# A change to a kernel

A Trainium2 kernel in raw Bass. Each change is traced through the code before it is run; then its result is given, and at the end why.

## The inputs

From the reference program:

~~~python
kernel_name = 'mk_audio_tower_d1_tok_audfeat4096_r4_b67b80'
~~~

The reference program's inputs, by name, type and shape:

~~~text
x: float32 [32, 256, 256]
L0_tok_W_proj: float32 [1024, 1024]
L0_tok_b_proj: float32 [1024]
L0_tok_ln_g: float32 [1024]
L0_tok_ln_b: float32 [1024]
L0_tok_W_wgen: float32 [1024, 40]
L0_tok_b_wgen: float32 [40]
L0_tok_W_ff: float32 [1024, 1024]
L0_tok_b_ff: float32 [1024]
L0_attn_w_qkv: float32 [1536, 1024]
L0_attn_b_qkv: float32 [1536]
L0_attn_w_o: float32 [1024, 512]
L0_attn_b_o: float32 [1024]
L0_ffn_up: float32 [16, 64, 256]
L0_ffn_down: float32 [16, 256, 64]
L0_ffn_perm: int32 [1024]
~~~

## The kernel

This version passes the check below. Parts that the changes do not touch are left out, as marked.

~~~python
import concourse.bass as bass
from concourse import mybir
from contextlib import ExitStack
BATCH, FRAMES, CHANNELS, STRIDE = 32, 256, 256, 4
SEQ = FRAMES // STRIDE
D = CHANNELS * STRIDE
TOKENS = BATCH * SEQ
P = 128
KB = D // P
N = 512
CH = TOKENS // N
TILES = N // P
TAPS, CONV_HEADS = 5, 8
LOGITS = TAPS * CONV_HEADS
PART = 512
HEAD = 64
PAIRS = PART // P
# ... lines 18 to 25 left out
UNITS = TILES * CONV_HEADS
def audio_tower(nc, x_t, w_proj, w_ff, w_gen, w_qkv_t, w_o_t, up, down, vecs, b_gen, perm, *outs):
# ... lines 28 to 31 left out
    vals_s = nc.dram_tensor("vals_s", [CH, P, PAIRS * N], F32, kind="Internal").ap()
# ... lines 33 to 36 left out
    with ctx:
# ... lines 38 to 42 left out
        KIB = 1024
        R1, R2, CONST = 0, 64 * KIB, 128 * KIB
        STAGE = CONST + 7 * KIB
        LNT = STAGE + 8 * KIB
# ... lines 47 to 59 left out
        smax = place("smax", [P, 2, TILES], F32, CONST + 4992)
        ssum = place("ssum", [P, 2, TILES], F32, CONST + 5056)
# ... lines 62 to 70 left out
        rstd = place("rstd", [P, N], F32, LNT + 8 * KIB)
# ... lines 72 to 100 left out
        dc = place("dc", [P, KB, N], F32, R1)
        v_h = place("v_h", [P, TILES, PART], F32R, R1 + 16 * KIB)
        v_l = place("v_l", [P, TILES, PART], F32R, R1 + 24 * KIB)
# ... lines 104 to 117 left out
        wo_h = place("wo_h", [P, PAIRS, D], F32R, R2)
        wo_l = place("wo_l", [P, PAIRS, D], F32R, R2 + 16 * KIB)
        vs_h = place("vs_h", [P, PAIRS, N], F32R, R1)
        vs_l = place("vs_l", [P, PAIRS, N], F32R, R1 + 8 * KIB)
        vs = place("vs", [P, PAIRS, N], F32, E + 16 * KIB)
# ... lines 123 to 149 left out
        ln_pool, ln_mean, ln_d, ln_sq, ln_var, ln_std, ln_rstd = (
            sem(s) for s in ("ln_pool", "ln_mean", "ln_d", "ln_sq", "ln_var", "ln_std", "ln_rstd"))
# ... lines 152 to 155 left out
        sm5, exp5, skewed, band_ld = (sem(s) for s in ("sm5", "exp5", "skewed", "band_ld"))
# ... lines 157 to 162 left out
        c_ld, xc_sc, xc_hi, xc_lo, xc_used = (sem(s) for s in ("c_ld", "xc_sc", "xc_hi", "xc_lo", "xc_used"))
        v_mm, v_hi, v_lo, qk_mm, qk_hi, qk_lo = (
            sem(s) for s in ("v_mm", "v_hi", "v_lo", "qk_mm", "qk_hi", "qk_lo"))
        s_mm, s_masked, s_max, s_sub, s_exp, s_sum, s_rec, s_norm = (
            sem(s) for s in ("s_mm", "s_masked", "s_max", "s_sub", "s_exp", "s_sum", "s_rec", "s_norm"))
        pt_mm, pt_hi, pt_lo, pv_mm, vo_ev, vo_st = (
            sem(s) for s in ("pt_mm", "pt_hi", "pt_lo", "pv_mm", "vo_ev", "vo_st"))
# ... lines 170 to 177 left out
        def since(e, s, c, per, k):
            if isinstance(c, int):
                if c * per + k > 0:
                    e.wait_ge(s, c * per + k)
            else:
                e.wait_ge(s, c * per + k)
        def chunks(e, first, last, body):
            body(first)
            if last - first > 1:
                with e.Fori(first + 1, last) as c:
# ... lines 188 to 193 left out
        def weight_units():
            units = []
            for half in range(2):
                for k in range(KB):
                    cols = slice(half * N, half * N + N)
                    units.append((w_proj[k * P:(k + 1) * P, cols], wp_h[:, k, cols], wp_l[:, k, cols], "v"))
            for half in range(2):
                for k in range(KB):
                    cols = slice(half * N, half * N + N)
                    units.append((w_ff[k * P:(k + 1) * P, cols], wf_h[:, k, cols], wf_l[:, k, cols], "g"))
            for k in range(KB):
                units.append((w_qkv_t[k * P:(k + 1) * P, 2 * PART:3 * PART], wv_h[:, k, :], wv_l[:, k, :], "v"))
            for k in range(KB):
                for col, h, l, who in ((0, wq_h, wq_l, "g"), (1, wk_h, wk_l, "v")):
                    units.append((w_qkv_t[k * P:(k + 1) * P, col * PART:(col + 1) * PART],
                                  h[:, k, :], l[:, k, :], who))
            for half in range(2):
                for k in range(PAIRS):
                    cols = slice(half * N, half * N + N)
                    units.append((w_o_t[k * P:(k + 1) * P, cols], wo_h[:, k, cols], wo_l[:, k, cols], "g"))
            for k in range(0, KB, 2):
                src = up[2 * k:2 * k + 4].rearrange("(a s) d m -> (s d) a m", s=2)
                units.append((src, up_h[:, k:k + 2, :], up_l[:, k:k + 2, :], "g"))
            for head in range(0, FF_HEADS, 4):
                src = down[head:head + 4].rearrange("h (b p) d -> p h b d", p=P)
                sl = slice(2 * head, 2 * head + 8)
                units.append((src, dn_h[:, sl, :], dn_l[:, sl, :], "g"))
            return units
        units = weight_units()
        U_PROJ, U_FF, U_V, U_QK, U_O, U_UP, U_DN, U_END = 0, 16, 32, 40, 56, 64, 68, 72
        lo_before = [[sum(1 for u in units[:n] if u[3] == who) for n in range(len(units) + 1)] for who in "vg"]
        def wait_units(e, upto):
            if lo_before[0][upto]:
                e.wait_ge(w_lo_v, lo_before[0][upto])
            if lo_before[1][upto]:
                e.wait_ge(w_lo_g, lo_before[1][upto])
        def unit_load(e, u):
            if u >= 4:
                who = 0 if units[u - 4][3] == "v" else 1
                e.wait_ge((w_lo_v, w_lo_g)[who], lo_before[who][u - 3])
            src = units[u][0]
# ... lines 235 to 249 left out
        def unit_views(u):
            st = stage[:, u % 4, :]
            if u < U_UP:
                return [(st, units[u][1], units[u][2])]
            if u < U_DN:
                return [(st.rearrange("p (a m) -> p a m", a=2), units[u][1], units[u][2])]
            v4 = st.rearrange("p (a s b d) -> p a s b d", a=2, s=2, b=2)
            out_views = []
            for s in range(2):
                h, l = (t.rearrange("p (a s b) (c d) -> p a s b c d", a=2, s=2, c=2)[:, :, s, :, s, :]
                        for t in (units[u][1], units[u][2]))
                out_views.append((v4[:, :, s], h, l))
            return out_views
        def unit_hi(act, u):
            act.wait_ge(stage_ld[u % 4], slot_count(u))
            for i, (st, h, _) in enumerate(unit_views(u)):
                ins = act.activation(h, st, ACT.Copy)
            ins.then_inc(w_hi, 1)
        def unit_lo(e, u):
            e.wait_ge(w_hi, u + 1)
            e.wait_ge(stage_ld[u % 4], slot_count(u))
            s = w_lo_v if units[u][3] == "v" else w_lo_g
            for i, (st, h, l) in enumerate(unit_views(u)):
                ins = e.tensor_tensor(l, st, h.bitcast(F32), ALU.subtract)
            ins.then_inc(s, 1)
# ... lines 275 to 284 left out
        def ln_mean_pe(pe, L):
            since(pe, ln_pool, L, 14, 7)
            since(pe, ln_std, L - 1, 1, 1)
# ... lines 288 to 292 left out
        def ln_square_act(act, L, k, d):
# ... lines 294 to 296 left out
            act.activation(sq[:, k % 2, :], d, ACT.Square).then_inc(ln_sq, 1)
        def ln_var_pool(g, L):
            for k in range(1, KB):
                since(g, ln_sq, L, 8, k + 1)
# ... lines 301 to 305 left out
        def ln_var_pe(pe, L):
            since(pe, ln_pool, L, 14, 14)
            since(pe, ln_d, L, 8, 8)
            pe.matmul(bank[LN_BANK][:, :], mean_w[:, :], vacc[:, :], start=True, stop=True).then_inc(ln_var, 1)
        def ln_std_act(act, L, last_scale):
            since(act, ln_var, L, 1, 1)
            last_scale(act)
            act.activation(rstd[:, :], bank[LN_BANK][:, :], ACT.Sqrt, bias=eps[:, 0:1]).then_inc(ln_std, 1)
        def ln_rstd_dve(v, L):
            since(v, ln_std, L, 1, 1)
            v.reciprocal(rstd[:, :], rstd[:, :]).then_inc(ln_rstd, 1)
            since(v, ln_rstd, L, 1, 1)
# ... lines 318 to 332 left out
        def stat_square_act(act, L, k):
            since(act, ln_d, L, 8, k + 1)
            act.activation(sq[:, k % 2, :], sq[:, k % 2, :], ACT.Square).then_inc(ln_sq, 1)
# ... lines 336 to 342 left out
        def stat_std_act(act, L, b=LN_BANK):
            since(act, ln_var, L, 1, 1)
            act.activation(rstd[:, :], bank[b][:, :], ACT.Sqrt, bias=eps[:, 0:1]).then_inc(ln_std, 1)
        def stat_recip_dve(v, L):
            since(v, ln_std, L, 1, 1)
            v.reciprocal(rstd[:, :], rstd[:, :]).then_inc(ln_rstd, 1)
        block = ctx.enter_context(nc.Block())
        @block.sync
        def _(sp):
# ... lines 352 to 368 left out
            def stat_store(S, i):
# ... lines 370 to 372 left out
                else:
                    sp.wait_ge(ln_rstd, S + 1 if S < CH else S + CH + 1)
                    sp.dma_start(stat_s[S, 1:2, :], rstd[0:1, :]).then_inc(st_st, 16)
# ... lines 376 to 379 left out
            def b_load(n):
                if n == 0:
                    sp.wait_ge(band_zeroed, 16)
                elif n == 1:
# ... lines 384 to 393 left out
            def band_skew(n):
                sp.wait_ge(sm5, n * 7 + 7)
                sp.wait_ge(band_zeroed, 16)
                if n > 0:
                    sp.wait_ge(band_ld, 16 * n)
# ... lines 399 to 401 left out
            def band_load(n):
# ... lines 403 to 409 left out
                sp.dma_start(dst[:, :, :], src.rearrange("u (t n) -> t u n", t=P)).then_inc(band_ld, 16)
# ... lines 411 to 425 left out
            for u in range(U_FF + 4, U_V):
# ... lines 427 to 432 left out
            def ff_store(c, m):
                sp.wait_ge(ff_add, 8 * c + m + 1)
                sp.dma_start(h1_s[c, :, m * N:(m + 1) * N], fo[:, m % 2, :]).then_inc(fo_st[m % 2], 16)
            def c_load(n):
                if n == 0:
                    sp.wait_ge(yr_hi, KB * CH)
                else:
                    sp.wait_ge(xc_lo, n * KB)
                for i in range(2):
                    sp.wait_ge(fo_st[i], 16 * 4 * (n + 1))
                sp.dma_start(dc[:, :, :], h1_s[n]).then_inc(c_ld, 16)
            for c in range(CH):
                res_load(c, 0)
                res_load(c, 1)
                if c + 2 < CH:
                    b_load(c + 2)
                if c == CH - 1:
                    for u in range(U_V, U_V + 4):
                        unit_load(sp, u)
                for m in range(KB):
# ... lines 453 to 461 stand in the diff
                unit_load(sp, u)
            def vs_load(c):
                if c == 0:
                    sp.wait_ge(qk_mm, 8 * CH)
                else:
                    sp.wait_ge(vs_lo, 4 * c)
                sp.wait_ge(vo_st, 16 * 4 * (c + 1))
                sp.dma_start(vs[:, :, :], vals_s[c]).then_inc(vs_ld, 16)
            def h2_load(c):
                if c == 0:
                    sp.wait_ge(qk_mm, 8 * CH)
                elif c == 1:
                    sp.wait_ge(pv_mm, 8 * CH)
                else:
                    sp.wait_ge(ln_d, 8 * (2 * CH + c - 1))
                for g in range(2):
                    if c >= 2:
                        sp.wait_ge(o_st[c % 2][g], 16 * (c // 2))
                    sp.dma_start(h2[c % 2][:, 4 * g:4 * g + 4, :], h1_s[c, :, g * 4 * N:(g + 1) * 4 * N])\
                      .then_inc(o_ld[c % 2][g], 16)
# ... lines 482 to 494 stand in the diff
                        if m == 1:
                            vs_load(0)
                            h2_load(0)
            for u in range(U_UP, U_END):
                unit_load(sp, u)
            h2_load(1)
            def d_stat_load(n):
                sp.wait_ge(st_st, 32 * (CH + n + 1))
                if n > 0:
                    sp.wait_ge(xd_sc, 8 * n)
                sp.dma_start(mtd[:, :], stat_s[CH + n, 0].partition_broadcast(P)).then_inc(d_ld, 16)
                sp.dma_start(rtd[:, :], stat_s[CH + n, 1].partition_broadcast(P)).then_inc(d_ld, 16)
            for c in range(CH):
                if c + 1 < CH:
                    vs_load(c + 1)
                if c > 0:
                    stat_store(CH + c - 1, 0)
                for g in range(2):
                    sp.wait_ge(o_ev, 8 * c + 4 * g + 4)
                    sp.dma_start(h2_s[c][g * 4 * P:(g + 1) * 4 * P, :].rearrange("(k p) n -> p k n", p=P),
# ... lines 515 to 528 left out
        def _(g):
# ... lines 530 to 560 left out
            for u in range(U_FF, U_V):
                unit_lo(g, u)
            def b_add(c, m):
                since(g, ff_ev, c, 8, m + 1)
                since(g, res_ld[m % 2], c, 64, 16 * (m // 2 + 1))
                g.tensor_tensor(fo[:, m % 2, :], fo[:, m % 2, :], res[:, m % 2, :], ALU.add).then_inc(ff_add, 1)
            def c_sum(n):
                since(g, c_ld, n, 16, 16)
                ln_sum_pool(g, n + CH, lambda k: dc[:, k, :])
            with g.Fori(0, CH - 2) as c:
                for m in range(KB):
                    b_add(c, m)
            for m in range(6):
                b_add(CH - 2, m)
            c_sum(0)
            for m in range(6, KB):
                b_add(CH - 2, m)
            ln_var_pool(g, CH)
            for m in range(KB):
                b_add(CH - 1, m)
            for u in range(U_V, U_O):
                if units[u][3] == "g":
                    unit_lo(g, u)
# ... lines 584 to 589 stand in the diff
            g.wait_ge(pv_mm, 8 * CH)
            g.memset(dn_h[:, :, :].bitcast(F32), 0.0).then_inc(dn_zero, 1)
            g.memset(dn_l[:, :, :].bitcast(F32), 0.0).then_inc(dn_zero, 1)
            g.wait_ge(dn_zero, 2)
            for u in range(U_UP, U_END):
                unit_lo(g, u)
            def o_sum(c):
                for k in range(1, KB):
                    g.wait_ge(o_ev, 8 * c + k + 1)
                    stat_sum_pool(g, 2 * CH + c, k, lambda i: h2[c % 2][:, i, :])
            def gather(n):
                for half in range(2):
                    g.wait_ge(o_st[n % 2][half], 16 * (n // 2 + 1))
                if n == 1:
                    g.wait_ge(o_mm, 8 * CH)
                if n >= 2:
                    g.wait_ge(d_st, 16 * KB * (n - 1))
                for k in range(KB):
                    g.indirect_dma_start(out=hg[:, hg_block(n) + k, :], out_offset=None, in_=h2_s[n],
                                         in_offset=bass.IndirectOffsetOnAxis(ap=rows[:, k:k + 1], axis=0))\
                     .then_inc(g_ld, 16)
# ... lines 611 to 631 left out
        def _(act):
# ... lines 633 to 637 left out
            for k in range(KB):
                unit_hi(act, U_PROJ + k)
                a_high(0, k)
            for k in range(KB):
                unit_hi(act, U_PROJ + KB + k)
# ... lines 643 to 651 left out
            def a_step(c):
                if not (isinstance(c, int) and c == 0):
# ... lines 654 to 657 left out
                if not (isinstance(c, int) and c == 0):
# ... lines 659 to 669 left out
            def y_base(n, k):
# ... lines 671 to 673 left out
                src, dst = (db0, yb0) if isinstance(n, int) and n == 0 else (db, yb)
                act.activation(dst[:, k, :], src[:, k, :], ACT.Identity,
                               bias=vec[:, LN_B + k:LN_B + k + 1]).then_inc(y_b, 1)
            def y_high(n, k):
                since(act, yr_used, n, 8, k - 1)
                src = db0 if isinstance(n, int) and n == 0 else db
# ... lines 680 to 720 left out
            for u in range(U_FF, U_FF + 4):
                unit_hi(act, u)
# ... lines 723 to 732 left out
            for u in range(U_FF + 4, U_FF + 8):
                unit_hi(act, u)
            stat_std_act(act, LAST)
            def c_squares(n):
                for k in range(KB):
                    ln_square_act(act, n + CH, k, dc[:, k, :])
            def c_std(n):
                if isinstance(n, int) and n == 0:
                    last = lambda e: e.wait_ge(st_st, 32 * CH)
                else:
                    last = lambda e: since(e, xc_sc, n - 1, 8, 8)
                ln_std_act(act, n + CH, last)
            def xc_high(n, k):
                since(act, xc_sc, n, 8, k + 1)
                released(act, n - 1, k, KB, xc_used, qk_mm)
                act.activation(xc_h[:, k, :], dc[:, k, :], ACT.Copy).then_inc(xc_hi, 1)
            def b_step(c, ahead):
                first = isinstance(c, int) and c == 0
                for k in range(KB if ahead else 0):
                    y_base(c + 1, k)
                    y_high(c + 1, k)
                    if first:
                        unit_hi(act, U_FF + 8 + k)
                if ahead:
                    gate_logits(c + 1)
                else:
                    c_squares(0)
                ff_relu(c, 0)
                if first:
                    act.wait_ge(st_st, 32 * CH)
                ff_relu(c, 1)
                if ahead:
                    gate_exp(c + 1)
                ff_relu(c, 2)
                if not ahead:
                    c_std(0)
# ... lines 769 to 772 left out
                for h in range(CONV_HEADS + 1):
                    if ahead and h < CONV_HEADS:
# ... lines 775 to 777 left out
                    if ahead and h > 0:
# ... lines 779 to 782 left out
            def c_softmax_exp(c, m):
                for j in range(2):
                    since(act, s_sub, c, 8, 2 * m + j + 1)
                    act.activation(pr[:, j, :], pr[:, j, :], ACT.Exp).then_inc(s_exp, 1)
            def c_qk(c, m):
                for i, b0 in ((0, B_Q), (1, B_K)):
                    since(act, qk_mm, c, 8, 2 * m + i + 1)
                    if i == 0:
                        since(act, s_mm, c, 8, 2 * m)
                    act.activation(qk_h[:, i, :], bank[i][:, :], ACT.Identity,
                                   bias=vec[:, b0 + m:b0 + m + 1]).then_inc(qk_hi, 1)
            def c_pt(c, m):
                for j in range(2):
                    since(act, pt_mm, c, 8, 2 * m + j + 1)
                    since(act, pv_mm, c, 8, 2 * m + j - 1)
                    act.activation(pt_h[:, j, :], bank[PT_BANK[j]][:, :], ACT.Copy).then_inc(pt_hi, 1)
            def c_vals(c, m):
                for j in range(2):
                    rowsj = slice(HEAD * j, HEAD * j + HEAD)
                    since(act, pv_mm, c, 8, 2 * m + j + 1)
                    if j == 0:
                        since(act, vo_st, c, 64, 16 * m)
                    act.activation(vo[rowsj, :], bank[7][rowsj, :], ACT.Identity,
# ... lines 806 to 837 stand in the diff
                c_qk(c, 3)
                c_vals(c, 1)
                if not ahead:
# ... lines 841 to 852 stand in the diff
                    since(act, vs_ld, c, 16, 16)
                    released(act, c - 1, k, PAIRS, vs_used, o_mm)
                    act.activation(vs_h[:, k, :], vs[:, k, :], ACT.Copy).then_inc(vs_hi, 1)
            chunks(act, 0, CH - 1, lambda c: c_step(c, True))
            c_step(CH - 1, False)
            vs_high(0, range(PAIRS))
            act.wait_ge(dn_zero, 2)
            for u in range(U_UP, U_END):
                unit_hi(act, u)
            def xd_high(n, k):
                since(act, xd_sc, n, 8, k + 1)
                since(act, up_mm, n - 1, 32, 4 * k + 4)
                act.activation(xd_h[:, k, :], dd[:, k, :], ACT.Copy).then_inc(xd_hi, 1)
            for c in range(CH):
                if c > 0:
                    L = 2 * CH + c - 1
                    if c == 1:
                        act.wait_ge(vo_st, 64 * CH)
                    stat_copy_act(act, L, CH + c - 1)
                    for k in range(KB):
                        stat_square_act(act, L, k)
                if c + 1 < CH:
                    vs_high(c + 1, range(PAIRS - 1))
                if c > 0:
                    stat_std_act(act, L, VAR_BANK)
                if c + 1 < CH:
                    vs_high(c + 1, [PAIRS - 1])
# ... lines 880 to 891 left out
            def d_step(c, ahead):
                first = isinstance(c, int) and c == 0
                for a in range(KB):
                    gelus(c, a)
                    if first:
# ... lines 897 to 901 left out
                    if ahead:
                        for k in XD_SPLIT.get(a, ()):
                            xd_high(c + 1, k)
                if first:
# ... lines 906 to 909 left out
        def _(v):
# ... lines 911 to 914 left out
            for k in range(KB):
                unit_lo(v, U_PROJ + k)
                a_low(0, k)
            for k in range(KB):
                unit_lo(v, U_PROJ + KB + k)
# ... lines 920 to 931 left out
            def y_center(n, k):
                if k == 0:
                    since(v, b_ld, n, 48, 48)
                t = db0 if isinstance(n, int) and n == 0 else db
                v.tensor_tensor(t[:, k, :], t[:, k, :], mt[:, :], ALU.subtract).then_inc(y_cent, 1)
            def y_scale(n, k):
                since(v, y_cent, n, 8, k + 1)
                t = db0 if isinstance(n, int) and n == 0 else db
                v.scalar_tensor_tensor(out=t[:, k, :], in0=t[:, k, :], scalar=vec[:, LN_G + k:LN_G + k + 1],
                                       in1=rt[:, :], op0=ALU.mult, op1=ALU.mult).then_inc(y_scaled, 1)
# ... lines 942 to 946 left out
            def y_low(n, k):
                since(v, y_b, n, 8, k + 1)
                since(v, yr_hi, n, 8, k + 1)
                src = yb0 if isinstance(n, int) and n == 0 else yb
                v.tensor_tensor(yr_l[:, k % 2, :], src[:, k, :], yr_h[:, k % 2, :].bitcast(F32),
                                ALU.subtract).then_inc(yr_lo, 1)
            def gates(n):
# ... lines 954 to 956 left out
                v.tensor_tensor(lg5[:, :, :].rearrange("p (t h) k -> p t (h k)", t=TILES),
                                bank[gate_turn_bank(n)][:, 0:TILES * LOGITS].rearrange("p (t n) -> p t n", t=TILES),
                                bgen[:, :].unsqueeze(1).to_broadcast([P, TILES, LOGITS]),
# ... lines 960 to 968 left out
                v.reciprocal(su5[:, :], su5[:, :]).then_inc(sm5, 1)
                v.tensor_tensor(wk5[:, :, :], lg5[:, :, :], valid[:, :].unsqueeze(1).to_broadcast(per),
                                ALU.mult).then_inc(sm5, 1)
                since(v, sm5, n, 7, 6)
                v.tensor_tensor(wk5[:, :, :], wk5[:, :, :], su5[:, :].unsqueeze(2).to_broadcast(per),
                                ALU.mult).then_inc(sm5, 1)
# ... lines 975 to 999 left out
                if h < CONV_HEADS:
                    turn_low(0, h)
                if h > 0:
                    stat_center_dve(v, LAST, LAST, h - 1, ho[:, h - 1, :])
                    conv_low(0, h - 1)
            y_prep(1)
            stat_recip_dve(v, LAST)
            def b_step(c, ahead):
                for k in range(KB):
                    y_low(c + 1, k)
                gates(c + 1)
                if ahead:
                    y_prep(c + 2)
                for h in range(CONV_HEADS + 1):
                    if h < CONV_HEADS:
                        turn_low(c + 1, h)
                    if h > 0:
                        conv_low(c + 1, h - 1)
            chunks(v, 0, CH - 2, lambda c: b_step(c, True))
            b_step(CH - 2, False)
# ... lines 1020 to 1028 stand in the diff
                since(v, xc_hi, n, 8, k + 1)
                since(v, xc_sc, n, 8, k + 1)
                v.tensor_tensor(xc_l[:, k, :], dc[:, k, :], xc_h[:, k, :].bitcast(F32),
                                ALU.subtract).then_inc(xc_lo, 1)
            def c_qk(c, m):
                for i, b0 in ((0, B_Q), (1, B_K)):
                    since(v, qk_hi, c, 8, 2 * m + i + 1)
                    v.scalar_tensor_tensor(out=qk_l[:, i, :], in0=bank[i][:, :],
                                           scalar=vec[:, b0 + m:b0 + m + 1], in1=qk_h[:, i, :].bitcast(F32),
                                           op0=ALU.add, op1=ALU.subtract).then_inc(qk_lo, 1)
            def c_softmax_in(c, m):
                for j in range(2):
                    i = 2 * m + j + 1
                    S = bank[4 + j]
                    view = S[:, :].rearrange("p (t n) -> p t n", t=TILES)
                    since(v, s_mm, c, 8, i)
                    v.memset(smax[:, j, :], 0.0)
                    v.copy_predicated(view, masked[:, :].unsqueeze(1).to_broadcast([P, TILES, P]),
                                      negs[:, :].unsqueeze(1).to_broadcast([P, TILES, P])).then_inc(s_masked, 1)
                    since(v, s_masked, c, 8, i)
                    v.tensor_reduce(smax[:, j, :], view, AX.X, ALU.max).then_inc(s_max, 1)
                    since(v, s_max, c, 8, i)
                    since(v, pt_mm, c, 8, i - 2)
                    v.tensor_tensor(pr[:, j, :].rearrange("p (t n) -> p t n", t=TILES), view,
                                    smax[:, j, :].unsqueeze(2).to_broadcast([P, TILES, P]),
                                    ALU.subtract).then_inc(s_sub, 1)
            def c_softmax_out(c, m):
                for j in range(2):
                    i = 2 * m + j + 1
                    view = pr[:, j, :].rearrange("p (t n) -> p t n", t=TILES)
                    since(v, s_exp, c, 8, i)
                    v.tensor_reduce(ssum[:, j, :], view, AX.X, ALU.add).then_inc(s_sum, 1)
                    since(v, s_sum, c, 8, i)
                    v.reciprocal(ssum[:, j, :], ssum[:, j, :]).then_inc(s_rec, 1)
                    since(v, s_rec, c, 8, i)
                    v.tensor_tensor(view, view, ssum[:, j, :].unsqueeze(2).to_broadcast([P, TILES, P]),
                                    ALU.mult).then_inc(s_norm, 1)
            def c_pt(c, m):
                for j in range(2):
                    since(v, pt_hi, c, 8, 2 * m + j + 1)
# ... lines 1069 to 1110 stand in the diff
            def o_low(c, ks):
                for k in ks:
                    since(v, vs_hi, c, 4, k + 1)
                    v.tensor_tensor(vs_l[:, k, :], vs[:, k, :], vs_h[:, k, :].bitcast(F32),
                                    ALU.subtract).then_inc(vs_lo, 1)
            def o_evac(c, ms):
                for m in ms:
                    v.wait_ge(o_ld[c % 2][m // 4], 16 * (c // 2 + 1))
                    v.wait_ge(o_mm, 8 * c + m + 1)
                    v.scalar_tensor_tensor(out=h2[c % 2][:, m, :], in0=bank[m][:, :],
                                           scalar=vec[:, B_O + m:B_O + m + 1], in1=h2[c % 2][:, m, :],
                                           op0=ALU.add, op1=ALU.add).then_inc(o_ev, 1)
            def o_center(c, ks):
                for k in ks:
                    stat_center_dve(v, 2 * CH + c, CH + c, k, h2[c % 2][:, k, :])
            def d_prep(n, ks):
                for k in ks:
                    if k == 0:
                        since(v, g_ld, n, 16 * KB, 16 * KB)
                        since(v, d_ld, n, 32, 32)
                    since(v, xd_lo, n - 1, 8, k + 1)
                    since(v, xd_hi, n - 1, 8, k + 1)
                    if isinstance(n, int):
# ... lines 1134 to 1137 left out
                for k in ks:
                    since(v, d_cent, n, 8, k + 1)
                    v.tensor_tensor(dd[:, k, :], dd[:, k, :], rtd[:, :], ALU.mult).then_inc(xd_sc, 1)
# ... lines 1141 to 1145 left out
            o_low(0, range(PAIRS))
            for c in range(CH):
# ... lines 1148 to 1153 left out
                if c + 1 < CH:
                    o_low(c + 1, range(PAIRS - 1))
# ... lines 1156 to 1158 left out
                if c + 1 < CH:
                    o_low(c + 1, [PAIRS - 1])
# ... lines 1161 to 1166 left out
            def d_add(c, a):
                since(v, g_used, c, 32, 4 * a + 4)
                if isinstance(c, int):
# ... lines 1170 to 1173 left out
            def d_step(c, ahead):
                first = isinstance(c, int) and c == 0
                for a in range(KB):
# ... lines 1177 to 1182 left out
                    elif not first:
                        d_add(c - 1, KB - 1)
                    if first:
# ... lines 1186 to 1188 left out
                    if ahead:
# ... lines 1190 to 1192 left out
                if first:
# ... lines 1194 to 1198 left out
        def _(pe):
            def a_group(c, g, k):
                ms = A_GROUPS[g]
                if k == 0:
                    since(pe, a_ev, c - 1, 8, ms[-1] + 1)
                    if g == 2:
                        since(pe, ln_std, c - 1, 1, 1)
                if g == 0:
                    since(pe, a_lo, c, 8, k + 1)
                if isinstance(c, int) and c == 0 and g < 2:
# ... lines 1209 to 1217 left out
            def a_step(c):
                later = not (isinstance(c, int) and c == 0)
                for g in range(3):
                    for k in range(KB):
                        a_group(c, g, k)
                        if later and (g, k) == (0, 2):
                            if isinstance(c, int):
# ... lines 1225 to 1227 left out
                        if later and (g, k) == (1, 1):
# ... lines 1229 to 1233 left out
            def gate_block(n, k):
                since(pe, yr_lo, n, 8, k + 1)
                if k == 0:
                    if isinstance(n, int) and n < 2:
# ... lines 1238 to 1243 left out
            def gate_turn(n):
                for t in range(TILES):
# ... lines 1246 to 1248 left out
            def turn(n, h):
                first = isinstance(n, int) and n == 0
                if h == 0:
                    since(pe, y_b, n, 8, 8)
                    if first:
                        pe.wait_ge(sm5, 1)
                if h < 2 and not first:
# ... lines 1256 to 1258 left out
                y, b = (yb0, band0) if first else (yb, band)
                for t in range(TILES):
# ... lines 1261 to 1263 left out
                if h == 0:
                    since(pe, band_ld, n, 16, 16)
                if h >= 2:
                    since(pe, ar_lo, n, 8, h - 1)
                for t in range(TILES):
# ... lines 1269 to 1271 left out
            def conv(n, h):
# ... lines 1273 to 1278 left out
                for t in range(TILES):
# ... lines 1280 to 1283 left out
            def ff_group(c, g, k):
# ... lines 1285 to 1287 left out
                if isinstance(c, int) and c == 0 and g < 2:
# ... lines 1289 to 1295 left out
            def b_step(c, ahead):
                first = isinstance(c, int) and c == 0
                gates = GATES_AT[first]
                for i in range(2 * KB):
                    if not ahead and i == 1:
                        pe.wait_ge(ff_ev, 8 * (CH - 1))
                        ln_mean_pe(pe, CH)
                    if not ahead and i == 9:
                        ln_var_pe(pe, CH)
                    if ahead and i == TURN_AFTER[first]:
                        since(pe, lg_ev, c + 1, 1, 1)
                    ff_group(c, i // KB, i % KB)
                    if ahead:
                        for j in gates.get(i, ()):
                            gate_block(c + 1, j)
                    if ahead and i == TURN_AFTER[first]:
                        gate_turn(c + 1)
                if ahead:
                    turn(c + 1, 0)
                    since(pe, sm5, c + 1, 7, 1)
                if isinstance(c, int) and c == 0:
                    pe.wait_ge(ln_std, CH)
                elif ahead:
                    since(pe, ff_ev, c - 1, 8, 8)
                else:
                    pe.wait_ge(ln_std, CH + 1)
                for k in range(KB):
                    ff_group(c, 2, k)
                    if ahead:
# ... lines 1325 to 1331 left out
                if k == 2:
                    pe.wait_ge(a_ev, 8 * LAST)
                    stat_mean_pe(pe, LAST - 1)
            for k in range(KB):
                a_group(LAST, 1, k)
                gate_block(0, k)
                if k == 1:
                    stat_var_pe(pe, LAST - 1, LAST - 1)
            pe.wait_ge(lg_ev, 1)
            for k in range(KB):
                a_group(LAST, 2, k)
                if k == 1:
                    pe.wait_ge(a_ev, 8 * LAST + 1)
                    gate_turn(0)
            pe.wait_ge(a_ev, 8 * CH)
            turn(0, 0)
            stat_mean_pe(pe, LAST)
            for h in range(CONV_HEADS):
                if h + 1 < CONV_HEADS:
                    turn(0, h + 1)
                conv(0, h)
# ... lines 1353 to 1381 stand in the diff
                        if k == KB - 1:
# ... lines 1383 to 1388 stand in the diff
                    since(pe, s_sub, c, 8, 2 * m + j - 1)
                    r = slice(HEAD * j, HEAD * j + HEAD)
                    for t in range(TILES):
                        cols = slice(t * P, (t + 1) * P)
                        mm = split3(pe, bank[4 + j][:, cols], (qk_h[r, 0, cols], qk_l[r, 0, cols]),
                                    (qk_h[r, 1, cols], qk_l[r, 1, cols]), True, True)
                    mm.then_inc(s_mm, 1)
            def c_turn(c, m):
                for j in range(2):
                    since(pe, s_norm, c, 8, 2 * m + j + 1)
                    if m == 0 and j == 0:
                        since(pe, v_lo, c, 4, 4)
                    since(pe, pt_lo, c, 8, 2 * m + j - 1)
                    for t in range(TILES):
                        cols = slice(t * P, (t + 1) * P)
                        mm = pe.transpose(bank[PT_BANK[j]][:, cols], pr[:, j, cols], ident[:, :])
                    mm.then_inc(pt_mm, 1)
            def c_mix(c, m):
                for j in range(2):
                    since(pe, pt_lo, c, 8, 2 * m + j + 1)
                    since(pe, vo_ev, c, 8, 2 * m + j)
                    since(pe, v_lo, c, 4, 4)
                    for t in range(TILES):
                        cols = slice(t * P, (t + 1) * P)
                        pair = slice(m * P, (m + 1) * P)
                        mm = split3(pe, bank[7][:, cols], (v_h[:, t, pair], v_l[:, t, pair]),
# ... lines 1415 to 1443 stand in the diff
                    wait_units(pe, U_O + PAIRS * g + k + 1)
                if k == 0 and c > 0:
                    pe.wait_ge(o_ev, 8 * (c - 1) + ms[-1] + 1)
                if k == 0 and g == 1 and c > 1:
                    pe.wait_ge(ln_std, 2 * CH + c - 1)
                if k == 0 and g == 2 and c > 0:
                    pe.wait_ge(st_copied, CH + c)
                if g == 0:
                    since(pe, vs_lo, c, 4, k + 1)
                for m in ms:
                    cols = slice(m * P, (m + 1) * P)
                    mm = split3(pe, bank[m][:, :], (wo_h[:, k, cols], wo_l[:, k, cols]),
                                (vs_h[:, k, :], vs_l[:, k, :]), k == 0, k == PAIRS - 1)
                    if k == PAIRS - 1:
                        mm.then_inc(o_mm, 1)
                if g == 2 and k < PAIRS - 1:
                    mm.then_inc(vs_used, 1)
            pe.wait_ge(vo_ev, 8 * CH)
            for c in range(CH):
                for g in range(3):
                    for k in range(PAIRS):
# ... lines 1465 to 1488 left out
            def d_step(c, ahead):
                for a in range(KB):
                    for i in range(FFB):
                        if a + 1 < KB:
                            ff_up(c, a + 1, i)
                        elif ahead:
                            ff_up(c + 1, 0, i)
                        ff_down(c, a, i)
                    if isinstance(c, int) and c == 0 and a == 0:
                        stat_mean_pe(pe, 3 * CH - 1)
                if isinstance(c, int) and c == 0:
                    stat_var_pe(pe, 3 * CH - 1, 2 * CH - 1)
            pe.wait_ge(o_ev, 8 * CH)
            pe.wait_ge(ln_std, 3 * CH - 1)
# ... lines 1503 to 1518 left out
def gate_turn_bank(n):
    return 0 if isinstance(n, int) and n == 0 else 7
# ... lines 1521 to 1553 left out
~~~

## The check

Each version is built for the chip and then run in the instruction-level simulator with its race detector on. The run must end, and the outputs must be finite and agree with the reference within bounds. A version can fail by a data race, a semaphore race, a deadlock, NaN or inf, wrong values, a read of memory that it has not written, or a refusal by the build. The simulator fills memory that was never written with NaN and refuses most reads of bytes that still belong to an earlier tile.

## Change 1, to the kernel above

~~~diff
--- before.py
+++ after.py
@@ -453,9 +453,10 @@
                     if m == 2 and c + 1 < CH:
                         band_skew(c + 1)
                         band_load(c + 1)
-                    if m == 2 and c == CH - 2:
+                    ff_store(c, m)
+                    if m == 5 and c == CH - 2:
+                        sp.wait_ge(band_ld, 16 * CH)
                         c_load(0)
-                    ff_store(c, m)
                     if m + 2 < KB:
                         res_load(c, m + 2)
             for u in range(U_V + 4, U_O):
@@ -482,13 +483,14 @@
             def vo_store(c, m):
                 sp.wait_ge(vo_ev, 8 * c + 2 * m + 2)
                 sp.dma_start(vals_s[c, :, m * N:(m + 1) * N], vo[:, :]).then_inc(vo_st, 16)
+            c_load(1)
             for c in range(CH):
-                if c + 1 < CH:
-                    c_load(c + 1)
-                else:
+                if c + 1 == CH:
                     for u in range(U_O, U_O + 4):
                         unit_load(sp, u)
                 for m in range(PAIRS):
+                    if m == PAIRS - 1 and c + 2 < CH:
+                        c_load(c + 2)
                     vo_store(c, m)
                     if c + 1 == CH:
                         unit_load(sp, U_O + 4 + m)
@@ -584,6 +586,9 @@
             with g.Fori(1, CH) as n:
                 c_sum(n)
                 ln_var_pool(g, n + CH)
+                since(g, ln_rstd, n + CH, 1, 1)
+                for k in range(KB):
+                    g.tensor_tensor(dc[:, k, :], dc[:, k, :], rstd[:, :], ALU.mult).then_inc(xc_sc, 1)
             g.wait_ge(v_mm, 4 * CH)
             for u in range(U_O, U_UP):
                 unit_lo(g, u)
@@ -806,32 +811,38 @@
                                    bias=vec[rowsj, B_V + m:B_V + m + 1]).then_inc(vo_ev, 1)
             for u in range(U_V, U_V + 16):
                 unit_hi(act, u)
-            def c_step(c, ahead):
-                for t in range(TILES):
+            def c_values(c, ts):
+                for t in ts:
                     since(act, v_mm, c, 4, t + 1)
                     since(act, pv_mm, c - 1, 8, 8)
                     act.activation(v_h[:, t, :], bank[t][:, :], ACT.Copy).then_inc(v_hi, 1)
-                if isinstance(c, int) and c == 0:
-                    for u in range(U_V + 16, U_O):
-                        unit_hi(act, u)
-                c_qk(c, 0)
+            c_values(0, range(TILES))
+            for u in range(U_V + 16, U_O):
+                unit_hi(act, u)
+            c_qk(0, 0)
+            def c_step(c, ahead):
+                later = not (isinstance(c, int) and c == 0)
                 c_softmax_exp(c, 0)
+                if later:
+                    c_values(c, (0, 1))
+                    c_vals(c - 1, PAIRS - 1)
+                    c_values(c, (2, 3))
+                if ahead:
+                    c_squares(c + 1)
+                c_qk(c, 1)
+                c_pt(c, 0)
+                c_softmax_exp(c, 1)
                 if not ahead:
                     for u in range(U_O, U_O + 4):
                         unit_hi(act, u)
-                c_qk(c, 1)
-                c_pt(c, 0)
-                c_softmax_exp(c, 1)
                 if ahead:
-                    c_squares(c + 1)
+                    c_std(c + 1)
                 c_qk(c, 2)
                 c_vals(c, 0)
                 if not ahead:
                     unit_hi(act, U_O + 4)
                 c_pt(c, 1)
                 c_softmax_exp(c, 2)
-                if ahead:
-                    c_std(c + 1)
                 if ahead:
                     for k in range(KB):
                         xc_high(c + 1, k)
@@ -841,12 +852,14 @@
                     unit_hi(act, U_O + 5)
                 c_pt(c, 2)
                 c_softmax_exp(c, 3)
+                if ahead:
+                    c_qk(c + 1, 0)
                 c_vals(c, 2)
                 if not ahead:
                     unit_hi(act, U_O + 6)
                 c_pt(c, 3)
-                c_vals(c, 3)
                 if not ahead:
+                    c_vals(c, 3)
                     unit_hi(act, U_O + 7)
             def vs_high(c, ks):
                 for k in ks:
@@ -1020,9 +1033,9 @@
             def c_center(n):
                 for k in range(KB):
                     ln_center_dve(v, n + CH, k, dc[:, k, :], dc[:, k, :])
-            def c_scale(n):
-                ln_rstd_dve(v, n + CH)
-                since(v, ln_sq, n + CH, 8, 8)
+            def c_scale_first():
+                ln_rstd_dve(v, CH)
+                v.wait_ge(ln_sq, 8 * CH + 8)
                 for k in range(KB):
                     v.tensor_tensor(dc[:, k, :], dc[:, k, :], rstd[:, :], ALU.mult).then_inc(xc_sc, 1)
             def xc_low(n, k):
@@ -1069,42 +1082,50 @@
                     v.tensor_tensor(pt_l[:, j, :], bank[PT_BANK[j]][:, :], pt_h[:, j, :].bitcast(F32),
                                     ALU.subtract).then_inc(pt_lo, 1)
             c_center(0)
-            c_scale(0)
+            c_scale_first()
             for k in range(KB):
                 xc_low(0, k)
             for u in range(U_V, U_V + 16):
                 if units[u][3] == "v":
                     unit_lo(v, u)
-            def c_step(c, ahead):
-                for t in range(TILES):
+            def c_values(c, ts):
+                for t in ts:
                     since(v, v_hi, c, 4, t + 1)
                     v.tensor_tensor(v_l[:, t, :], bank[t][:, :], v_h[:, t, :].bitcast(F32),
                                     ALU.subtract).then_inc(v_lo, 1)
-                if isinstance(c, int) and c == 0:
-                    for u in range(U_V + 16, U_O):
-                        if units[u][3] == "v":
-                            unit_lo(v, u)
-                c_qk(c, 0)
+            c_values(0, range(TILES))
+            for u in range(U_V + 16, U_O):
+                if units[u][3] == "v":
+                    unit_lo(v, u)
+            c_qk(0, 0)
+            def c_step(c, ahead):
+                later = not (isinstance(c, int) and c == 0)
                 c_softmax_in(c, 0)
                 c_softmax_out(c, 0)
+                if later:
+                    c_values(c, range(TILES))
                 if ahead:
                     c_center(c + 1)
                 c_qk(c, 1)
                 c_pt(c, 0)
                 c_softmax_in(c, 1)
                 c_softmax_out(c, 1)
+                if ahead:
+                    since(v, ln_std, c + 1 + CH, 1, 1)
+                    v.reciprocal(rstd[:, :], rstd[:, :]).then_inc(ln_rstd, 1)
                 c_qk(c, 2)
                 c_pt(c, 1)
                 c_softmax_in(c, 2)
                 c_softmax_out(c, 2)
                 if ahead:
-                    c_scale(c + 1)
                     for k in range(KB):
                         xc_low(c + 1, k)
                 c_qk(c, 3)
                 c_pt(c, 2)
                 c_softmax_in(c, 3)
                 c_softmax_out(c, 3)
+                if ahead:
+                    c_qk(c + 1, 0)
                 c_pt(c, 3)
             chunks(v, 0, CH - 1, lambda c: c_step(c, True))
             c_step(CH - 1, False)
@@ -1353,29 +1374,35 @@
             stat_var_pe(pe, LAST, LAST)
             chunks(pe, 0, CH - 1, lambda c: b_step(c, True))
             b_step(CH - 1, False)
-            def c_values(c):
+            def c_values(c, ts):
                 if isinstance(c, int) and c == 0:
                     pe.wait_ge(ff_ev, 8 * CH)
-                since(pe, qk_lo, c - 1, 8, 8)
-                since(pe, pt_lo, c - 1, 8, 8)
-                since(pe, ln_std, c + CH, 1, 1)
+                elif 2 in ts:
+                    since(pe, pt_lo, c - 1, 8, 8)
+                else:
+                    since(pe, qk_lo, c, 8, 2)
                 for k in range(KB):
                     since(pe, xc_lo, c, 8, k + 1)
                     if isinstance(c, int) and c == 0:
                         wait_units(pe, U_V + k + 1)
-                    for t in range(TILES):
+                    for t in ts:
                         cols = slice(t * P, (t + 1) * P)
                         mm = split3(pe, bank[t][:, :], (xc_h[:, k, cols], xc_l[:, k, cols]),
                                     (wv_h[:, k, :], wv_l[:, k, :]), k == 0, k == KB - 1)
                         if k == KB - 1:
                             mm.then_inc(v_mm, 1)
-            def c_qk(c, m):
-                if m == 0:
+            def c_qk(c, m, beside=None):
+                first = isinstance(c, int) and c == 0
+                if m == 1 or (m == 0 and first):
                     since(pe, v_lo, c, 4, 2)
+                elif m == 0:
+                    since(pe, qk_lo, c - 1, 8, 8)
                 cols = slice(m * P, (m + 1) * P)
                 for k in range(KB):
-                    if isinstance(c, int) and c == 0 and m == 0:
-                        wait_units(pe, U_QK + 2 * k + 2)
+                    if m == 0:
+                        since(pe, xc_lo, c, 8, k + 1)
+                        if first:
+                            wait_units(pe, U_QK + 2 * k + 2)
                     for i, (wh, wl) in enumerate(((wq_h, wq_l), (wk_h, wk_l))):
                         mm = split3(pe, bank[i][:, :], (wh[:, k, cols], wl[:, k, cols]),
                                     (xc_h[:, k, :], xc_l[:, k, :]), k == 0, k == KB - 1)
@@ -1383,6 +1410,8 @@
                             mm.then_inc(qk_mm, 1)
                     if m == PAIRS - 1 and k < KB - 1:
                         mm.then_inc(xc_used, 1)
+                    if beside and k == 3:
+                        beside()
             def c_scores(c, m):
                 since(pe, qk_lo, c, 8, 2 * m + 2)
                 for j in range(2):
@@ -1415,29 +1444,34 @@
                                     (pt_h[:, j, cols], pt_l[:, j, cols]), True, True)
                     mm.then_inc(pv_mm, 1)
             def c_step(c, ahead):
-                c_values(c)
-                c_qk(c, 0)
+                later = not (isinstance(c, int) and c == 0)
                 c_scores(c, 0)
+                if later:
+                    c_values(c, (0, 1))
+                    c_mix(c - 1, 3)
+                    c_values(c, (2, 3))
                 if ahead:
                     ln_mean_pe(pe, c + 1 + CH)
                 c_qk(c, 1)
                 c_turn(c, 0)
                 c_scores(c, 1)
-                c_qk(c, 2)
+                c_qk(c, 2, (lambda: ln_var_pe(pe, c + 1 + CH)) if ahead else None)
                 c_mix(c, 0)
                 c_turn(c, 1)
                 c_scores(c, 2)
-                if ahead:
-                    ln_var_pe(pe, c + 1 + CH)
                 c_qk(c, 3)
                 c_mix(c, 1)
                 c_turn(c, 2)
                 c_scores(c, 3)
+                if ahead:
+                    c_qk(c + 1, 0)
                 c_mix(c, 2)
                 c_turn(c, 3)
-                c_mix(c, 3)
+            c_values(0, range(TILES))
+            c_qk(0, 0)
             chunks(pe, 0, CH - 1, lambda c: c_step(c, True))
             c_step(CH - 1, False)
+            c_mix(CH - 1, 3)
             def o_group(c, g, k):
                 ms = A_GROUPS[g]
                 if c == 0 and g < 2:
~~~

### Trace

1. Hunks in order.
 - SP phase B: `c_load(0)` moves from m == 2 to m == 5 of chunk CH-2, after `ff_store`, with a new `band_ld` wait. It touches `dc`, `c_ld` and `fo_st`.
 - SP phase C: `c_load(1)` goes before the loop, and `c_load(c + 2)` goes before `vo_store(c, 3)`.
 - GpSimd: eight `dc * rstd` multiplies per n = 1..3, each incrementing `xc_sc`, after a `ln_rstd` wait.
 - ScalarE `c_step`: `c_values` is split (0,1)/(2,3) around `c_vals(c - 1, 3)`; `c_squares`, `c_std`, `c_qk(c + 1, 0)` and the `unit_hi` calls move.
 - VectorE: `c_scale_first` serves chunk 0 only; `c_values` follows the first softmax; the reciprocal is inlined; `c_qk(c + 1, 0)` is pulled forward.
 - PE: `c_values(c, ts)` has new waits; `c_qk` gets `beside`; `c_mix(c - 1, 3)` moves between the two halves of `c_values(c)`; a final `c_mix(CH - 1, 3)` is added.

2. Sizes. TOKENS = 32*64 = 2048, so CH = 4, PAIRS = 4 and TILES = 4. Phase C runs c = 0, then `Fori(1, 3)`, then c = 3.

3. SP phase B. Can the new `band_ld` wait of 16*CH = 64 be met? At c = 2, m = 2, `band_load(3)` is issued, the fourth load of 16, before m = 5. GpSimd does `b_add(2, 0..5)` before `c_sum(0)`, and `ff_store(2, 5)` needs only `ff_add` 22, which is the sixth of those. The order is consistent, so no cycle arises here. Whatever `dc` shares bytes with in phase B is in left-out lines.

4. SP phase C. Loads are n = 1, then c + 2 = 2 (at c = 0) and 3 (at c = 1), so each of 1..3 is loaded once. `c_load(2)` waits `xc_lo` 16, which VectorE's `xc_low(1, k)` in `c_step(0)` supplies before `c_qk(0, 3)`. The preceding `vo_store(0, 2)` needs `vo_ev` 6, from ScalarE's `c_vals(0, 2)` in the same trip. Both are reachable.

5. GpSimd multiply. Are `rstd` and `dc` safe? `since(g, ln_rstd, n + CH, 1, 1)` for n = 1 waits for 6, the in-place reciprocal. `ln_var_pool` waits for all eight `ln_sq`, so the squares have read `dc`. The next `ln_std_act` overwrites `rstd` only after `since(e, xc_sc, n - 1, 8, 8)`. Operands are in SBUF, so GpSimd's lack of a PSUM path does not matter.
 `xc_sc` now has two incrementing engines. VectorE gives 1..8 for chunk 0. ScalarE's `c_std(1)` waits for 8 before `ln_std`, and `ln_rstd` 6 follows that, so GpSimd's 9..16 come strictly later. Ordered.

6. Statistics order in `c_step(0)`. ScalarE's `c_std(1)` now precedes `c_qk(0, 2)` and waits `ln_var`. PE issues `ln_var_pe` at k == 3 of its own `c_qk(0, 2)`, which needs `c_scores(0, 1)`, hence `qk_lo` 4 from VectorE's `c_qk(0, 1)`, already earlier. `ln_pool` 84 needs `c_squares(1)`, which ScalarE does before `c_qk(0, 1)`. VectorE waits `ln_std` only after `c_softmax_out(0, 1)`, whose `s_exp` ScalarE gives before `c_std(1)`. No cycle.

7. Lookahead `c_qk(1, 0)`. PE waits `qk_lo` 8, from VectorE's `c_qk(0, 3)`. ScalarE overwrites `qk_h` after `s_mm` 8, so `c_scores(0, 3)` has finished reading. VectorE's `qk_l` write follows `qk_hi`. This is ordered too.

8. First trip of the split values, c = 1. State at the end of trip 0: ScalarE has emitted `c_vals(0, 0)`, `c_vals(0, 1)` and `c_vals(0, 2)`. The line `if not ahead: c_vals(c, 3)` skips the fourth, because ahead is True. Each `c_vals` increments `vo_ev` once per j, so `vo_ev` tops out at 6. PE has issued `c_mix(0, 0..2)`, with `then_inc(pv_mm, 1)` once per j, so `pv_mm` is 6.

9. PE in trip 1: `c_scores(1, 0)`, then `c_values(1, (0, 1))` with `qk_lo` 8 + 2 met by the lookahead, giving `v_mm` 6. Then `c_mix(0, 3)`, whose line is `since(pe, vo_ev, c, 8, 2 * m + j)`.
 - j = 0: waits `vo_ev` >= 6, met. `pv_mm` becomes 7.
 - j = 1: waits `vo_ev` >= 7. That seventh increment is `c_vals(0, 3)` with j = 0 on ScalarE. Both j use bank 7, which explains the wait.

10. ScalarE in trip 1: `c_softmax_exp(1, 0)`, then `c_values(c, (0, 1))`. Its body for t = 0 is `since(act, v_mm, c, 4, t + 1)`, needing 5, met; then `since(act, pv_mm, c - 1, 8, 8)`, needing `pv_mm` >= 0*8 + 8 = 8. Only `c_mix(0, 3)` with j = 1 gives the eighth increment. ScalarE's `c_vals(c - 1, PAIRS - 1)` stands after this call in its own stream.

11. Is there another way out? Could the `pv_mm` wait be vacuous, as at c = 0? There `since` skips a non-positive count, but at c = 1 the value is 8. Could someone else raise `vo_ev`? The only printed increment is in `c_vals`, on ScalarE. Could PE pass the wait? PE's matmuls are in program order, and the Trainium skill's TensorE page states that only LDWEIGHTS is pulled ahead, so the `pv_mm` increment cannot overtake the wait. The loop closes: ScalarE waits `pv_mm` 8 from PE, and PE waits `vo_ev` 7 from ScalarE.

12. Was the cycle there before? Previously `c_vals(c, 3)` ended trip c, ahead of `c_values(c + 1)`, so `vo_ev` 7 arrived before ScalarE asked for `pv_mm` 8. The move put the consumer first. The wait is needed for `v_h`, which `c_mix(0, 3)` still reads.

13. Knock-on: VectorE waits `v_hi` 5 after `c_softmax_out(1, 0)`, and SP waits `vo_ev` 8 in `vo_store(0, 3)`. Both stop as well.

14. Remaining place: last-trip `unit_hi(U_O..)` writes `wo_h` in R2. It sits after ScalarE's `c_values(3, ...)` with `v_mm` 16, and SP loads those units after `vo_store(2, 3)`. It would be ordered if reached.

15. Weighing. The traced prefix through trip 0 shows no race. The cycle in steps 9 and 10 does not depend on timing, so every schedule stops at c = 1 of phase C. The forecast is a hang, with ScalarE on `pv_mm` >= 8 and PE on `vo_ev` >= 7. An earlier race would have to come from the left-out `dc` overlaps of step 3, which the printed lines do not show.

Verdict before the run: it deadlocks (chance of passing: 3 in 100).

### Result

The version deadlocked.

~~~text
DeadlockException: Deadlock detected!
simulate(): machine quiescent with 8 timeline(s) still parked — deadlock:
  Core 0: ACT waits for PE, PE waits for ACT.
  The program has branches, so an instruction said to be still to come may never run.
  Core 0: ACT is stuck at I-2711 (Activation, kernel.py:818): pv_mm (Sem187) is 7 and must be >= 8. PE I-9203 (Matmult, kernel.py:279) adds 1 on each pass of its loop, and PE is stuck in that loop at I-9208; 17 more instructions would add to it.
  Core 0: PE is stuck at I-9208 (EventSemaphore, just before kernel.py:277): vo_ev (Sem188) is 6 and must be >= 7. ACT I-2725 (Activation, kernel.py:810) would add 1, but comes 6 instructions after I-2711, where ACT is stuck; 17 more instructions would add to it.
  Core 0: PL is stuck at I-1181 (TensorTensor, kernel.py:302): ln_sq (Sem130) is 48 and must be >= 50. ACT I-2745 (Activation, kernel.py:297) would add 1, but comes 15 instructions after I-2711, where ACT is stuck; 39 more instructions would add to it.
  Core 0: SP is stuck at I-545 (DMACopy, kernel.py:485): vo_ev (Sem188) is 6 and must be >= 8. ACT I-2725 (Activation, kernel.py:810) would add 1, but comes 6 instructions after I-2711, where ACT is stuck; 17 more instructions would add to it.
  Core 0: DVE is stuck at I-4916 (TensorTensor, kernel.py:1094): v_hi (Sem171) is 4 and must be >= 5. ACT I-2711 (Activation, kernel.py:818) would add 1, but ACT is stuck at it; 7 more instructions would add to it.
~~~

## Trying a fix

Steps 9 and 10 found it: the message shows ACT at `pv_mm` 7 of 8 and PE at `vo_ev` 6 of 7. ScalarE must evacuate the previous chunk's last pair before asking for that pair's second `c_mix`; the `v_h` wait itself stays.

~~~diff
--- before.py
+++ after.py
@@ -825,6 +825,6 @@
                 c_softmax_exp(c, 0)
                 if later:
+                    c_vals(c - 1, PAIRS - 1)
                     c_values(c, (0, 1))
-                    c_vals(c - 1, PAIRS - 1)
                     c_values(c, (2, 3))
                 if ahead:
~~~

PE reaches `c_mix(c - 1, 3)` without needing `v_hi` of chunk c, so ScalarE's `c_vals` gets `pv_mm` 7, gives `vo_ev` 7, and the eighth `pv_mm` follows before `v_h` is overwritten. Its `vo_st` wait needs only `vo_store(c - 1, 2)`, already issuable. Banks 0 and 1 stay guarded by `v_lo`. The main risk is a second fault in trips 1 to 3 or the following phase, which the run never reached; the left-out placements also count. Chance of passing: 88 in 100.

The patched version passed the check.

The run confirms that the swap removes the cycle and that no second fault appears in the simulator; the patched version was not run on a chip. It cures the fault: every wait stays, and the split around `c_mix(c - 1, 3)` on PE remains. Nothing usable is given up, as `c_values` could not pass its `pv_mm` wait earlier. The forecast's "trips 1 to 3 ... which the run never reached" is inexact: the first run stopped inside trip 1.

## Why change 1 failed

The rule comes from the code and the first message: on one in-order queue, an instruction must not wait for a count that can be reached only after a later instruction of that queue. Before the change, `c_vals(c, 3)` ended its own trip, ahead of the next `c_values`.

A chip would hang too (not run): the Trainium skill's hang page names unsatisfiable semaphore waits as a cause, and its PSUM page makes ScalarE's queue strict FIFO.

The trace in hindsight. The forecast of the deadlock was right. Steps 9 and 10 decided it, and step 13's stalls of VectorE and SP hold as well. The GpSimd stall was not listed; it is waiting for trip 1's `c_squares(2)`.

Step 3 left the overlaps of `dc` open, and step 14's "It would be ordered if reached" rests on what else lies in R2, which is in left-out lines; only the places of `wo_h` and `wo_l` are printed. The deadlock did not settle the latter. The patched version keeps the lines behind both, apart from the place of ScalarE's t = 0, 1 evacuations, and its run reported no fault there.

To carry over. When a step is software-pipelined by moving a consumer into the next trip, list each engine's waits and increments in the new order, and check that no wait needs a count whose producer is itself waiting, directly or through other engines, for a later instruction of the same queue.
